# A change to a kernel

A Trainium2 kernel in raw Bass. Each change is traced through the code before it is run; then its result is given, and at the end why.

## The inputs

From the reference program:

~~~python
kernel_name = 'mk_seq_postln_d1_jaxref_r8_d150b4'
~~~

The reference program's inputs, by name, type and shape:

~~~text
L0_attn_x: float32 [16, 512, 128]
L0_attn_gamma: float32 [128]
L0_attn_w_q: float32 [128, 128]
L0_attn_w_kv: float32 [128, 256]
L0_attn_w_out: float32 [128, 128]
L0_ffn_w1_w: float32 [512, 128]
L0_ffn_w1_s: float32 [512]
L0_ffn_w2_w: float32 [512, 128]
L0_ffn_w2_s: float32 [512]
L0_ffn_h1_w: float32 [512, 512]
L0_ffn_h1_s: float32 [512]
L0_ffn_h2_w: float32 [512, 512]
L0_ffn_h2_s: float32 [512]
L0_ffn_w3_w: float32 [128, 512]
L0_ffn_w3_s: float32 [128]
~~~

## The kernel

This version passes the check below. Parts that the changes do not touch are left out, as marked.

~~~python
from contextlib import ExitStack
import concourse.bass as bass
from concourse import mybir
F32 = mybir.dt.float32
F32R = mybir.dt.float32r
ALU = mybir.AluOpType
ACT = mybir.ActivationFunctionType
AX = mybir.AxisListType
P = 128
H, DH = 8, 16
MAIN, PROD8, ONE, LIN = 128, 128, 136, 137
FEAT, DUP, HEAD = 153, 153, 160
SIG, DEN = 16, 17
VS = DH + 1
KV = P + H * VS
REST = FEAT - MAIN
LN_EPS, DEN_EPS, NORM_EPS = 1e-5, 1e-5, 1e-12
FRONT, MIDDLE, FFN, TAIL = range(4)
RING = (
    ("stateT", MIDDLE, 0), ("restT", MIDDLE, 1), ("xT", FRONT, 2), ("acc0", MIDDLE, 0), ("acc1", MIDDLE, 1),
    ("kv0", FRONT, 3), ("kv1", FRONT, 2), ("kv2", FRONT, 3), ("kv3", FRONT, 2), ("qT", FRONT, 0), ("out", MIDDLE, 1),
    ("sq0", FRONT, 2), ("sq1", FRONT, 1), ("rest0", FRONT, 3), ("sq2", FRONT, 0), ("sq3", FRONT, 2), ("sq4", FRONT, 1),
    ("rest1", FRONT, 3), ("sq5", FRONT, 0), ("sq6", FRONT, 2), ("state", FRONT, 1), ("sq7", FRONT, 3))
FPS = (
    ("a0", FFN, 0), ("b0", FFN, 1), ("a1", FFN, 2), ("b1", FFN, 3), ("a2", FFN, 0), ("b2", FFN, 1), ("a3", FFN, 2),
    ("b3", FFN, 3), ("yT", TAIL, 0), ("two0", FFN, 1), ("two1", FFN, 2), ("two2", FFN, 3), ("two3", FFN, 0),
    ("three0", FFN, 1), ("three1", FFN, 3), ("three2", FFN, 2), ("x1T", MIDDLE, 0), ("three3", FFN, 1), ("y", FFN, 3))
def is_positive(count):
    return not isinstance(count, int) or count > 0
def bank_of(table, what):
    return next(b for w, _, b in table if w == what)
def writes_before(table, batches, t, what, bank=None):
    if not isinstance(t, int):
        full = max(stage for _, stage, _ in table)
        per_step = sum(bank in (None, b) for _, _, b in table)
        return per_step * (t - full) + writes_before(table, batches, full, what, bank)
    at = [w for w, _, _ in table].index(what)
    return sum(bank in (None, b) and (step < t or n < at) and 0 <= step - stage < batches
               for step in range(t + 1) for n, (_, stage, b) in enumerate(table))
def build(nc, x, w_q, w_kv, w_out, w1t, w2t, h1t, h2t, w3t, scales, consts, sel_d, out):
    B, N, D = x.shape
    HID = w1t.shape[1]
    NT = N // P
    KT = HID // P
    assert D == P and H * DH == P and NT == 4 and KT == 4 and B % 2 == 0
    x_d = x.rearrange("b (p j) d -> b p j d", j=NT)
    out_d = out.rearrange("b (p j) d -> b p j d", j=NT)
    with ExitStack() as ctx:
        def sb(name, shape, dt=F32):
            return ctx.enter_context(nc.sbuf_tensor(name, shape, dt))
        def sem(name):
            return ctx.enter_context(nc.semaphore(name))
        ring = ctx.enter_context(nc.psum_tensor("ring", [P, 4, 512], F32))
        fps = ctx.enter_context(nc.psum_tensor("fps", [P, 4, 512], F32))
# ... lines 55 to 74 left out
        WN = oh2 + KT * HID
        LOADS = (2, 1, 1, 1)
        w_parts = ((0, o3), (o3, oh1), (oh1, oh2), (oh2, WN))
        middle_of_rest = oh1 + 3 * N + 5 * N // 2
        CHECKS = ((0, o3, 0), (o3, oh1, 1), (oh1, oh1 + 3 * N, 2), (oh1 + 3 * N, middle_of_rest, 3),
                  (middle_of_rest, WN, 3))
        w_hi = sb("w_hi", [P, WN], F32R)
        w_raw = sb("w_raw", [P, WN])
        x_b = [sb(f"x_b{p}", [P, NT, D]) for p in range(2)]
        sq = sb("sq", [P, NT, D])
        ss = sb("ss", [P, NT])
        ssc = sb("ssc", [P, NT])
        rn = sb("rn", [P, NT])
        xn = sb("xn", [P, NT, D])
        xnT_hi = sb("xnT_hi", [P, N], F32R)
        xnT_lo = sb("xnT_lo", [P, N], F32R)
        v_one = sb("v_one", [P, NT, H, 2 * DH])
# ... lines 92 to 94 left out
        qT = [sb(f"qT{g}", [P, N], F32R) for g in range(2)]
# ... lines 96 to 116 left out
        z, o_b = (gate_zo[:, n * N:(n + 1) * N].rearrange("p (j d) -> p j d", j=NT) for n in (2, 3))
# ... lines 118 to 127 left out
        sel_ready = sem("sel_ready")
        qkv_w_loaded, w_out_loaded = sem("qkv_w_loaded"), sem("w_out_loaded")
        ffn_w_loaded = [sem(f"ffn_w_loaded{n}") for n in range(4)]
        x_loaded = [sem(f"x_loaded{p}") for p in range(2)]
        stored = sem("stored")
        consts_set = sem("consts_set")
        qkv_w_ready = sem("qkv_w_ready")
# ... lines 135 to 137 left out
        sq_ready, ss_ready, ssc_ready, rn_ready, xn_ready = (
            sem(n) for n in ("sq_ready", "ss_ready", "ssc_ready", "rn_ready", "xn_ready"))
        x_hi_ready, q_hi_ready, q_lo_ready = sem("x_hi_ready"), sem("q_hi_ready"), sem("q_lo_ready")
        ring_full = sem("ring_full")
        ring_free = [sem(f"ring_free{b}") for b in range(4)]
# ... lines 143 to 157 left out
        def peeled(step, t):
            step(t, t % 2, *(0 <= t - stage < B for stage in range(4)))
        def steps_from_2(eng, step):
            peeled(step, 2)
            with eng.Fori(0, B // 2 - 2) as r:
                for half in range(2):
                    step(2 * r + 3 + half, (1 + half) % 2, True, True, True, True)
            for t in range(B - 1, B + 3):
                peeled(step, t)
        def written(table, t, what):
            return writes_before(table, B, t, what) + 1
        def read(table, t, what):
            return writes_before(table, B, t, what, bank_of(table, what)) + 1
        def is_step(t, n):
            return isinstance(t, int) and t == n
# ... lines 173 to 178 left out
        def low_bits(a, b):
            return w_raw[:, a:b].bitcast(mybir.dt.uint16).rearrange("p (n two) -> p n two", two=2)[:, :, 0]
# ... lines 181 to 186 left out
            return eng.tensor_tensor(out, fixed, moved, ALU.mult)
        @block.sync
        def _(sp):
            sp.dma_start(x_b[0][:, :, :], x_d[0]).then_inc(x_loaded[0], 16)
            sp.dma_start(w_qkv_raw[:, 0:2 * P], w_kv).then_inc(qkv_w_loaded, 16)
            sp.dma_start(w_qkv_raw[:, 2 * P:], w_q).then_inc(qkv_w_loaded, 16)
            def load_ffn_weights(part, *weights):
                for o, w in weights:
                    k, n = w.shape[0] // P, w.shape[1]
                    sp.dma_start(w_raw[:, o:o + k * n].rearrange("p (k n) -> p k n", k=k),
                                 w.rearrange("(k p) n -> p k n", p=P)).then_inc(ffn_w_loaded[part], 16)
            def step(t, par, front, middle, ffn, tail):
                if front and not is_step(t, B - 1):
                    if middle:
                        sp.wait_ge(ring_free[bank_of(RING, "out")], read(RING, t, "out"))
                    sp.dma_start(x_b[1 - par][:, :, :],
                                 x_d[bass.ds(t + 1, 1)].rearrange("b p j d -> (b p) j d")
                                 ).then_inc(x_loaded[1 - par], 16)
                if tail:
                    sp.wait_ge(out_ready, t - 2)
                    sp.dma_start(out_d[bass.ds(t - 3, 1)].rearrange("b p j d -> (b p) j d"), o_b[:, :, :])\
                        .then_inc(stored, 16)
            load_ffn_weights(0, (o1, w1t), (o2, w2t))
            load_ffn_weights(1, (o3, w3t))
            sp.dma_start(sel_raw[:, :], sel_d).then_inc(sel_loaded, 16)
            peeled(step, 0)
            load_ffn_weights(2, (oh1, h1t))
            load_ffn_weights(3, (oh2, h2t))
            sp.dma_start(w_o[:, :], w_out).then_inc(w_out_loaded, 16)
            peeled(step, 1)
            steps_from_2(sp, step)
            sp.wait_ge(stored, 16 * B)
        @block.tensor
        def _(pe):
            def bank_wait(table, free, t, what):
                before = read(table, t, what) - 1
                if is_positive(before):
                    pe.wait_ge(free[bank_of(table, what)], before)
            def transpose_x(t):
                pe.wait_ge(xn_ready, t + 1)
                bank_wait(RING, ring_free, t, "xT")
                for j in range(NT):
                    mm = nc.tensor.transpose(ring[:, bank_of(RING, "xT"), j * P:(j + 1) * P], xn[:, j, :], ident)
                mm.then_inc(ring_full, 1)
                if is_step(t, 0):
                    keep_busy(256)
                    keep_busy(256)
            def project_kv(t, j):
                if j == 0:
                    pe.wait_ge(ring_free[bank_of(RING, "xT")], read(RING, t, "xT"))
                    if is_step(t, 0):
                        pe.wait_ge(qkv_w_ready, 7)
                bank_wait(RING, ring_free, t, f"kv{j}")
                for n, (x_part, w_part) in enumerate(((xnT_hi, w_qkv_hi), (xnT_hi, w_qkv_lo), (xnT_lo, w_qkv_hi))):
                    mm = nc.tensor.matmul(ring[:, bank_of(RING, f"kv{j}"), 0:KV], x_part[:, j * P:(j + 1) * P],
                                          w_part[:, 0:KV], start=(n == 0), stop=(n == 2))
                mm.then_inc(ring_full, 1)
            def project_q(t):
                bank_wait(RING, ring_free, t, "qT")
                for n, (x_part, w_part) in enumerate(((xnT_hi, w_qkv_hi), (xnT_hi, w_qkv_lo), (xnT_lo, w_qkv_hi))):
                    mm = nc.tensor.matmul(ring[:, bank_of(RING, "qT"), :], w_part[:, KV:], x_part[:, :],
                                          start=(n == 0), stop=(n == 2))
                mm.then_inc(ring_full, 1)
            def wait_q_lo(t, g):
                if g == 0:
# ... lines 252 to 282 left out
            def transpose_state(t):
                pe.wait_ge(ring_free[bank_of(RING, "state")], read(RING, t - 1, "state"))
                bank_wait(RING, ring_free, t, "stateT")
                for g in range(2):
                    mm = nc.tensor.transpose(ring[:, bank_of(RING, "stateT"), g * P:(g + 1) * P],
                                             st[:, g, 0:MAIN], ident)
                mm.then_inc(ring_full, 1)
            def transpose_rest(t):
                pe.wait_ge(st_rest_ready, t)
                bank_wait(RING, ring_free, t, "restT")
                nc.tensor.transpose(ring[:, bank_of(RING, "restT"), 0:P],
                                    st_rest[:, :, :, :].rearrange("p g j f -> p (g j f)"), ident).then_inc(ring_full, 1)
# ... lines 295 to 335 left out
            def layer1(t, m, in_full):
                for what, o in ((f"a{m}", o1), (f"b{m}", o2)):
                    bank_wait(FPS, f_free, t, what)
                    if what == "a0":
                        pe.wait_ge(f_free[bank_of(FPS, "x1T")], read(FPS, t - 1, "x1T"))
                    product(bank_of(FPS, what), o + m * P, x1T[0][:, :], x1T[1][:, :], True, True, in_full)\
                        .then_inc(f_full, 1)
# ... lines 343 to 357 left out
            def layer2(t, m, tiles, in_full):
                hidden(t, f"two{m}", oh1, HID, 0, None, m, tiles, in_full)
            def layer3(t, m, tiles, in_full):
                hidden(t, f"three{m}", oh2, HID, 1, "two", m, tiles, in_full)
# ... lines 362 to 370 left out
            def steps_with(in_full):
                def step(t, par, front, middle, ffn, tail):
# ... lines 373 to 393 left out
                    if middle:
                        transpose_state(t)
                        transpose_rest(t)
                    if front:
                        transpose_x(t)
                    if ffn:
                        layer1(t, 2, in_full)
                        layer1(t, 3, in_full)
# ... lines 402 to 471 left out
            def keep_busy(columns):
                ones = v_one[:, :, :, :].rearrange("p j h e -> p (j h e)")
                nc.tensor.matmul(fps[:, 0, 0:columns], ones[:, 0:P], ones[:, 0:columns], start=True, stop=True)
# ... lines 475 to 503 left out
                steps_from_2(pe, steps_with(False))
        @block.scalar
        def _(act):
            def square(t, par):
                act.wait_ge(x_loaded[par], 8 * (t + 2 - par))
                if is_positive(t):
                    act.wait_ge(ss_ready, t)
                nc.scalar.activation(sq[:, :, :], x_b[par][:, :, :], ACT.Square).then_inc(sq_ready, 1)
            def ring_copy(t, what, out, in_, scale=1.0, last=True):
                act.wait_ge(ring_full, written(RING, t, what))
                op = nc.scalar.activation(out, in_, ACT.Copy, scale=scale)
                if last:
                    op.then_inc(ring_free[bank_of(RING, what)], 1)
            def x_hi(t):
                act.wait_ge(ring_full, written(RING, t, "xT"))
                nc.scalar.activation(xnT_hi[:, :], ring[:, bank_of(RING, "xT"), :], ACT.Copy).then_inc(x_hi_ready, 1)
            def copy_kv(t, j):
                bank = ring[:, bank_of(RING, f"kv{j}"), :]
                k = bank[:, 0:P].rearrange("p (h e) -> p h e", e=DH)
                v = bank[:, P:KV].rearrange("p (h e) -> p h e", e=VS)
                ring_copy(t, f"kv{j}", phi_k[:, j, :, LIN:LIN + DH], k, last=False)
                ring_copy(t, f"kv{j}", phi_k[:, j, :, DUP:HEAD], k[:, :, 0:HEAD - DUP], last=False)
                ring_copy(t, f"kv{j}", v_one[:, j, :, 0:VS], v)
            def copy_q(t):
                act.wait_ge(ring_full, written(RING, t, "qT"))
                bank = ring[:, bank_of(RING, "qT"), :]
                nc.scalar.activation(qT[0][0:64, :], bank[0:64, :], ACT.Copy).then_inc(q_hi_ready, 1)
                nc.scalar.activation(qT[1][64:P, :], bank[64:P, :], ACT.Copy).then_inc(q_hi_ready, 1)
            def square_sums(t, *tiles):
                for f in tiles:
                    act.wait_ge(ring_full, written(RING, t, f"sq{f}"))
                    bank = bank_of(RING, f"sq{f}")
                    nc.scalar.activation(phiT[:, f, :], ring[:, bank, :], ACT.Square).then_inc(ring_free[bank], 1)
            def square_rest(t, g):
                bank = bank_of(RING, f"rest{g}")
                act.wait_ge(ring_full, written(RING, t, f"rest{g}"))
                nc.scalar.activation(restq[g][:, :], ring[:, bank, :], ACT.Square, bias=shift_c)\
                    .then_inc(ring_free[bank], 1)
# ... lines 542 to 544 left out
            def weights_low_bits(n):
                a, b, part = CHECKS[n]
                for loaded in range(1, part + 1):
                    act.wait_ge(ffn_w_loaded[loaded], 16 * LOADS[loaded])
                if n > 1:
                    act.wait_ge(lo_sums_ready, n - 1)
                unused = hid[1][1][:, :, :].rearrange("p k n -> p (k n)")
                nc.scalar.activation(unused[:, 0:b - a], low_bits(a, b), ACT.Copy, accum_out=lo_sums[:, n:n + 1])\
                    .then_inc(lo_sums_ready, 1)
# ... lines 554 to 556 left out
            def load_table(function, source=half_c):
                nc.scalar.activation(table_use[:, :], source, function)
            def silu(t, m):
                act.wait_ge(f_full, written(FPS, t, f"a{m}"))
                if m >= 2:
                    act.wait_ge(f_free[bank_of(FPS, f"b{m - 2}")], read(FPS, t, f"b{m - 2}"))
                nc.scalar.activation(gate[:, m % 2, :], fps[:, bank_of(FPS, f"a{m}"), :], ACT.Silu,
                                     scale=s1_c[:, m:m + 1]).then_inc(f_free[bank_of(FPS, f"a{m}")], 1)
# ... lines 565 to 567 left out
            def gelu(t, layer, m):
                what = f"{('two', 'three')[layer]}{m}"
                act.wait_ge(f_full, written(FPS, t, what))
                scale = (hs1_c, hs2_c)[layer][:, m:m + 1]
                bank = bank_of(FPS, what)
                nc.scalar.activation(hid[1 - layer][0][:, m, :], fps[:, bank, :], ACT.Gelu, scale=scale)\
                    .then_inc(gelu_hi_ready, 1)
                nc.scalar.activation(fps[:, bank, :], fps[:, bank, :], ACT.Gelu, scale=scale)\
                    .then_inc(gelu_ready, 1)
            def copy_y(t):
                act.wait_ge(f_full, written(FPS, t, "y"))
                nc.scalar.activation(yT[:, :], fps[:, bank_of(FPS, "y"), :], ACT.Copy, scale=s3_c)\
                    .then_inc(f_free[bank_of(FPS, "y")], 1)
            def step(t, par, front, middle, ffn, tail):
                if is_step(t, 2):
                    square_sums(1, 2)
                    silu(t, 0)
                    square_sums(1, 3)
                    silu(t, 1)
                    square(2, 0)
                    square_sums(1, 4)
                    square_rest(1, 1)
                    square_sums(1, 5, 6)
# ... lines 591 to 600 left out
                if middle:
                    ring_copy(t, "stateT", w_main[:, :], ring[:, bank_of(RING, "stateT"), 0:2 * P], half_c)
                    ring_copy(t, "restT", w_rest[:, :], ring[:, bank_of(RING, "restT"), 0:P])
                if front:
                    x_hi(t)
                if is_step(t, 0):
                    act.wait_ge(sel_loaded, 16)
                    nc.scalar.activation(sel[:, :], sel_raw[:, :], ACT.Copy).then_inc(sel_ready, 1)
                if is_step(t, 1):
                    weights_low_bits(3)
# ... lines 611 to 626 left out
                    copy_q(t)
                if front:
                    copy_kv(t, 3)
                if ffn:
                    gelu(t, 0, 0)
                    gelu(t, 0, 1)
                if front and not is_step(t, 0):
                    copy_q(t)
                if ffn:
                    gelu(t, 0, 2)
                    gelu(t, 0, 3)
                if is_step(t, 1):
                    load_table(ACT.Silu)
                if front:
                    square_sums(t, 0, 1)
                if ffn:
# ... lines 643 to 648 left out
                    square_sums(t, 2)
                if ffn:
                    gelu(t, 1, 1)
                if front and not is_step(t, 1) and not is_step(t, B - 1):
                    square(t + 1, 1 - par)
                if front and not is_step(t, 1):
                    square_sums(t, 3)
                if ffn:
# ... lines 657 to 670 left out
                if middle and not is_step(t, 1):
                    load_table(ACT.Silu)
            act.dma_start(col[:, :], scales).then_inc(scales_loaded, 16)
            act.dma_start(const[:, :], consts).then_inc(consts_loaded, 16)
            act.wait_ge(consts_set, 1)
            load_table(ACT.Square, v_one[:, 0, 0, 0:1])
            square(0, 0)
            weights_low_bits(1)
            act.wait_ge(consts_loaded, 16)
            peeled(step, 0)
            peeled(step, 1)
            act.wait_ge(scales_loaded, 16)
            steps_from_2(act, step)
        @block.vector
        def _(dve):
            def sum_squares(t):
                dve.wait_ge(sq_ready, t + 1)
                nc.vector.tensor_reduce(ss[:, :], sq[:, :, :], AX.X, ALU.add).then_inc(ss_ready, 1)
                dve.wait_ge(ss_ready, t + 1)
                if is_positive(t):
                    dve.wait_ge(rn_ready, t)
                nc.vector.tensor_scalar(ssc[:, :], ss[:, :], NORM_EPS ** 2, 1.0 / D, ALU.max, ALU.mult)\
                    .then_inc(ssc_ready, 1)
            def phi_k_main(t, j):
                dve.wait_ge(ring_free[bank_of(RING, f"kv{j}")], read(RING, t, f"kv{j}"))
                products(nc.vector, j).then_inc(phi_k_ready, 1)
            def x_lo(t):
                bank = bank_of(RING, "xT")
                dve.wait_ge(x_hi_ready, t + 1)
                nc.vector.tensor_tensor(xnT_lo[:, :], ring[:, bank, :], xnT_hi[:, :].bitcast(F32), ALU.subtract)\
                    .then_inc(ring_free[bank], 1)
            def q_lo(t, *groups):
                bank = bank_of(RING, "qT")
                if 0 in groups:
                    dve.wait_ge(q_hi_ready, 2 * t + 1)
                    nc.vector.tensor_tensor(qT[0][64:P, :], ring[0:64, bank, :], qT[0][0:64, :].bitcast(F32),
                                            ALU.subtract).then_inc(q_lo_ready, 1)
                if 1 in groups:
                    dve.wait_ge(q_hi_ready, 2 * t + 2)
                    nc.vector.tensor_tensor(qT[1][0:64, :], ring[64:P, bank, :], qT[1][64:P, :].bitcast(F32),
                                            ALU.subtract).then_inc(ring_free[bank], 1)
            def normalise(t):
                for g in range(2):
                    bank = bank_of(RING, f"acc{g}")
                    dve.wait_ge(ring_full, written(RING, t, f"acc{g}"))
                    nc.vector.transpose(num_tok[:, g * N:(g + 1) * N], ring[:, bank, :]).then_inc(ring_free[bank], 1)
                num = num_tok.rearrange("p (g b e) -> p g b e", g=2, e=32)
# ... lines 718 to 728 left out
            def norm_scale(n, sm, mv2, rs, s_mv, s_rs, dst, ready):
                dve.wait_ge(s_mv, n + 1)
                dve.wait_ge(s_rs, n + 1)
                for j in range(NT):
                    op = nc.vector.tensor_scalar(dst[:, j, :], sm[:, j, :], mv2[:, j, 0:1], rs[:, j:j + 1],
                                                 ALU.subtract, ALU.mult)
                op.then_inc(ready, 1)
            def sum_x1(t, par):
                bank = bank_of(RING, "out")
                dve.wait_ge(ring_full, written(RING, t, "out"))
                nc.vector.tensor_tensor(x1p[:, :, :].rearrange("p j d -> p (j d)"),
                                        x_b[par][:, :, :].rearrange("p j d -> p (j d)"), ring[:, bank, :],
                                        ALU.add).then_inc(ring_free[bank], 1)
                dve.wait_ge(ring_free[bank], read(RING, t, "out"))
                for j in range(NT):
                    nc.vector.bn_stats(stats[:, j, :], x1p[:, j, :])
                dve.drain()
                for j in range(NT):
                    op = nc.vector.bn_aggr(mv[:, j, :], stats[:, j, :])
                op.then_inc(mv_ready, 1)
                dve.wait_ge(mv_ready, t)
                nc.vector.tensor_scalar(veps[:, :], mv[:, :, 1], LN_EPS, None, ALU.add).then_inc(veps_ready, 1)
            def sum_z(t, par):
                bank = bank_of(FPS, "yT")
                if is_positive(t - 3):
                    dve.wait_ge(out_ready, t - 3)
                dve.wait_ge(f_full, written(FPS, t, "yT"))
                nc.vector.tensor_tensor(z[:, :, :].rearrange("p j d -> p (j d)"),
                                        x1[par][:, :, :].rearrange("p j d -> p (j d)"), fps[:, bank, :],
# ... lines 758 to 767 left out
            def x1_lo(t):
                bank = bank_of(FPS, "x1T")
                dve.wait_ge(x1hi_ready, t)
                nc.vector.tensor_tensor(x1T[1][:, :], fps[:, bank, :], x1T[0][:, :].bitcast(F32),
                                        ALU.subtract).then_inc(f_free[bank], 1)
            def gate_mult(t, m):
                a, b = f"a{m}", f"b{m}"
                dve.wait_ge(f_full, written(FPS, t, b))
                dve.wait_ge(f_free[bank_of(FPS, a)], read(FPS, t, a))
                nc.vector.scalar_tensor_tensor(out=h32[:, m, :], in0=fps[:, bank_of(FPS, b), :],
                                               scalar=s2_c[:, m:m + 1], in1=gate[:, m % 2, :], op0=ALU.mult,
                                               op1=ALU.mult).then_inc(f_free[bank_of(FPS, b)], 1)
            def gate_lo(t, m):
                dve.wait_ge(hi_ready, KT * (t - 2) + m + 1)
                nc.vector.tensor_tensor(hid[0][1][:, m, :], h32[:, m, :], hid[0][0][:, m, :].bitcast(F32),
                                        ALU.subtract).then_inc(split_ready, 1)
            def gelu_tile(t, layer, m):
                bank = bank_of(FPS, f"{('two', 'three')[layer]}{m}")
                hi, lo = hid[1 - layer][0][:, m, :], hid[1 - layer][1][:, m, :]
                dve.wait_ge(gelu_ready, 2 * KT * (t - 2) + KT * layer + m + 1)
                nc.vector.tensor_tensor(lo, fps[:, bank, :], hi.bitcast(F32), ALU.subtract)\
                    .then_inc(f_free[bank], 1)
            def step(t, par, front, middle, ffn, tail):
                if ffn:
                    gate_mult(t, 0)
                    gate_mult(t, 1)
                if is_step(t, 2):
                    sum_squares(2)
                if front:
                    x_lo(t)
                if ffn:
                    gate_lo(t, 0)
                    gate_mult(t, 2)
# ... lines 801 to 805 left out
                    normalise(t)
                if tail:
                    sum_z(t, 1 - par)
                if ffn:
                    gelu_tile(t, 0, 0)
                if front:
                    phi_k_main(t, 0)
                if ffn:
                    gelu_tile(t, 0, 1)
                if front:
                    q_lo(t, 0, 1)
                if ffn:
                    gelu_tile(t, 0, 2)
                if middle:
                    sum_x1(t, 1 - par)
                if ffn:
                    gelu_tile(t, 0, 3)
                if front:
                    phi_k_main(t, 1)
                if ffn:
                    gelu_tile(t, 1, 0)
                if middle:
# ... lines 828 to 835 left out
                    gelu_tile(t, 1, 2)
                if middle:
                    x1_lo(t)
                if front and not is_step(t, B - 1):
                    sum_squares(t + 1)
                if ffn:
                    gelu_tile(t, 1, 3)
                if tail:
# ... lines 844 to 846 left out
            def square_sums(t, f):
                bank = bank_of(RING, f"sq{f}")
                dve.wait_ge(ring_full, written(RING, t, f"sq{f}"))
                nc.vector.tensor_copy(phiT[:, f, :], ring[:, bank, :]).then_inc(sum_copied, 1)
                dve.wait_ge(sum_copied, 1)
                nc.vector.tensor_tensor(phiT[:, f, :], phiT[:, f, :], ring[:, bank, :], ALU.mult)\
                    .then_inc(ring_free[bank], 1)
            def first_step():
                x_lo(0)
# ... lines 856 to 865 left out
            def second_step():
# ... lines 867 to 873 left out
                nc.vector.tensor_reduce(lo_sum[:, :], fps[0:1, 3, 0:len(CHECKS)], AX.X, ALU.add)\
                    .then_inc(lo_sum_ready, 1)
                phi_k_main(1, 0)
                sum_x1(1, 0)
                q_lo(1, 0)
                norm_scale(0, x1p, mv, rstd, mv_ready, rstd_ready, x1[0], x1_ready)
                q_lo(1, 1)
                x1_lo(1)
                phi_k_main(1, 1)
                phi_k_main(1, 2)
                phi_k_main(1, 3)
# ... lines 885 to 887 left out
            w_v = w_qkv[:, P:KV].rearrange("p (h e) -> p h e", e=VS)
            nc.vector.tensor_scalar(w_qkv[:, 0:P], w_qkv_raw[:, 0:P], gam_c, None, ALU.mult).then_inc(qkv_w_ready, 1)
            nc.vector.tensor_scalar(w_v[:, :, 0:DH], w_qkv_raw[:, P:2 * P].rearrange("p (h e) -> p h e", e=DH), gam_c,
                                    None, ALU.mult).then_inc(qkv_w_ready, 1)
            nc.vector.tensor_scalar(w_qkv[:, KV:], w_qkv_raw[:, 2 * P:], gam_c, DH ** -0.5, ALU.mult, ALU.mult)\
                .then_inc(qkv_w_ready, 1)
# ... lines 894 to 896 left out
            dve.wait_ge(qkv_w_ready, 4)
            nc.vector.tensor_scalar(w_v[:, :, SIG], w_sum[:, :], 0.5, None, ALU.mult).then_inc(qkv_w_ready, 1)
            dve.wait_ge(qkv_w_ready, 5)
            nc.vector.tensor_copy(w_qkv_hi[:, :], w_qkv[:, :]).then_inc(qkv_w_ready, 1)
# ... lines 901 to 905 left out
            steps_from_2(dve, step)
        @block.gpsimd
        def _(pool):
            def normed_x(t, par):
                pool.wait_ge(ssc_ready, t + 1)
                nc.gpsimd.tensor_tensor(rn[:, :], ssc[:, :], neg_half, ALU.pow).then_inc(rn_ready, 1)
                pool.wait_ge(rn_ready, t + 1)
                if is_positive(t):
                    pool.wait_ge(ring_full, written(RING, t - 1, "xT"))
                nc.gpsimd.tensor_tensor(xn[:, :, :], x_b[par][:, :, :],
                                        rn[:, :].unsqueeze(2).to_broadcast([P, NT, D]), ALU.mult)\
                    .then_inc(xn_ready, 1)
            def k_small(t, pair):
                j0 = 2 * pair
                for j in (j0, j0 + 1):
                    pool.wait_ge(ring_free[bank_of(RING, f"kv{j}")], read(RING, t, f"kv{j}"))
                if is_positive(2 * t + pair):
                    pool.wait_ge(k_small_ready, 2 * t + pair)
                k = phi_k[:, j0:j0 + 2, :, LIN:LIN + DH]
                half_sum, ones = (v_one[:, j0:j0 + 2, :, n] for n in (SIG, DEN))
                nc.gpsimd.tensor_tensor(k_half[:, :, :], half_sum, neg_half[:, 0:2].unsqueeze(2).to_broadcast([P, 2, H]),
                                        ALU.subtract).then_inc(k_half_ready, 1)
                nc.gpsimd.tensor_tensor(phi_k[:, j0:j0 + 2, :, ONE], ones, half_sum, ALU.subtract)
                pool.wait_ge(k_half_ready, 2 * t + pair + 1)
                nc.gpsimd.tensor_tensor(k_mid[:, :, :, :], k, k_half[:, :, :].unsqueeze(3).to_broadcast([P, 2, H, DH]),
                                        ALU.subtract).then_inc(k_mid_ready, 1)
                nc.gpsimd.tensor_tensor(phi_k[:, j0:j0 + 2, :, PROD8:PROD8 + 8], k[:, :, :, 0:8], k[:, :, :, 8:16],
                                        ALU.mult)
                pool.wait_ge(k_mid_ready, 2 * t + pair + 1)
                nc.gpsimd.tensor_tensor(phi_k[:, j0:j0 + 2, :, 0:DH], k, k_mid[:, :, :, :], ALU.mult)\
                    .then_inc(k_small_ready, 1)
            def spread_rest(t):
                pool.wait_ge(ring_free[bank_of(RING, "state")], read(RING, t - 1, "state"))
                nc.gpsimd.tensor_tensor(st_rest[:, :, :, 0:REST],
                                        st[:, :, MAIN:FEAT].unsqueeze(2).to_broadcast([P, 2, 2, REST]),
                                        mask_rest.unsqueeze(1).to_broadcast([P, 2, 2, REST]), ALU.mult)\
                    .then_inc(st_rest_ready, 1)
            def inv_std(n, var_ready, var, rs, rs_ready):
                pool.wait_ge(var_ready, n + 1)
                nc.gpsimd.tensor_tensor(rs[:, :], var[:, :], neg_half[:, :], ALU.pow).then_inc(rs_ready, 1)
            def step(t, par, front, middle, ffn, tail):
                if middle:
                    spread_rest(t)
                if front:
                    k_small(t, 0)
                if tail:
                    inv_std(t - 3, zveps_ready, zveps, zrstd, zrstd_ready)
                if front:
                    k_small(t, 1)
                if middle:
                    inv_std(t - 1, veps_ready, veps, rstd, rstd_ready)
                if front and not is_step(t, B - 1):
                    normed_x(t + 1, 1 - par)
            nc.gpsimd.memset(v_one[:, :, :, :], 1.0)
            nc.gpsimd.memset(st_rest[:, :, :, :], 0.0).then_inc(consts_set, 1)
            pool.wait_ge(consts_loaded, 16)
            normed_x(0, 0)
            peeled(step, 0)
            spread_rest(1)
            k_small(1, 0)
            inv_std(0, veps_ready, veps, rstd, rstd_ready)
            pool.wait_ge(x1_ready, 1)
            k_small(1, 1)
            normed_x(2, 0)
            steps_from_2(pool, step)
def kernel(**inputs):
    import numpy as _np
    import concourse.bacc as _bacc
    from concourse import mybir as _mybir
    from concourse.bass_utils import run_bass_kernel_spmd as _run
    a = {k: _np.ascontiguousarray(v) for k, v in inputs.items()}
    data = {
        "x": a["L0_attn_x"], "w_q": a["L0_attn_w_q"], "w_kv": a["L0_attn_w_kv"], "w_out": a["L0_attn_w_out"],
    }
    by_half = data["w_q"].reshape(128, 2, 2, 2, DH).transpose(0, 2, 1, 3, 4)
    data["w_q"] = _np.ascontiguousarray(by_half.reshape(128, 128))
    data["w_out"] = _np.ascontiguousarray(data["w_out"].reshape(2, 4, DH, 128).transpose(1, 0, 2, 3).reshape(128, 128))
    for name in ("w1", "w2", "h1", "h2", "w3"):
        data[name] = _np.ascontiguousarray(a[f"L0_ffn_{name}_w"].T)
# ... lines 985 to 1002 left out
    arrays, args = {}, []
    for name, arr in data.items():
        arrays[f"in_{name}"] = arr
        args.append(nc.dram_tensor(f"in_{name}", arr.shape, _mybir.dt.from_np(arr.dtype), kind="ExternalInput").ap())
    args.append(nc.dram_tensor("out_0", data["x"].shape, _mybir.dt.float32, kind="ExternalOutput").ap())
    build(nc, *args)
    r = _run(nc, [arrays], core_ids=[0])
    return r.results[0]["out_0"]
~~~

## The check

Each version is built for the chip and then run in the instruction-level simulator with its race detector on. The run must end, and the outputs must be finite and agree with the reference within bounds. A version can fail by a data race, a semaphore race, a deadlock, NaN or inf, wrong values, a read of memory that it has not written, or a refusal by the build. The simulator fills memory that was never written with NaN and refuses most reads of bytes that still belong to an earlier tile. The race detector takes semaphore waits and drains, with what follows from them, as order. Queue order serves between TensorE's matmuls and transposes, except in the row-tile case below; on another engine it does not order a compute instruction's write after an earlier compute instruction's read, whatever the distance. It also counts as data races, when nothing orders them, two engines on one PSUM bank and 32-partition quadrant, reads included; two matmuls from different row tiles of one tiling mode into one bank and quadrant; and two Pool instructions in which different Q7 cores both read or both write the same 16 partitions, the cores being counted from each operand's start partition. A wait on an engine's compute instruction covers its earlier compute instructions. Most reads of SBUF or PSUM bytes last written under another tensor's name are refused, padding included.

## Change 1, to the kernel above

~~~diff
--- before.py
+++ after.py
@@ -25,26 +25,30 @@
     ("a0", FFN, 0), ("b0", FFN, 1), ("a1", FFN, 2), ("b1", FFN, 3), ("a2", FFN, 0), ("b2", FFN, 1), ("a3", FFN, 2),
     ("b3", FFN, 3), ("yT", TAIL, 0), ("two0", FFN, 1), ("two1", FFN, 2), ("two2", FFN, 3), ("two3", FFN, 0),
     ("three0", FFN, 1), ("three1", FFN, 3), ("three2", FFN, 2), ("x1T", MIDDLE, 0), ("three3", FFN, 1), ("y", FFN, 3))
+FIRST_ONLY = {"xT": 2}
 def is_positive(count):
     return not isinstance(count, int) or count > 0
 def bank_of(table, what):
     return next(b for w, _, b in table if w == what)
 def writes_before(table, batches, t, what, bank=None):
     if not isinstance(t, int):
-        full = max(stage for _, stage, _ in table)
-        per_step = sum(bank in (None, b) for _, _, b in table)
+        full = max([stage for _, stage, _ in table] + [FIRST_ONLY.get(w, 0) for w, _, _ in table])
+        per_step = sum(bank in (None, b) and w not in FIRST_ONLY for w, _, b in table)
         return per_step * (t - full) + writes_before(table, batches, full, what, bank)
     at = [w for w, _, _ in table].index(what)
-    return sum(bank in (None, b) and (step < t or n < at) and 0 <= step - stage < batches
-               for step in range(t + 1) for n, (_, stage, b) in enumerate(table))
-def build(nc, x, w_q, w_kv, w_out, w1t, w2t, h1t, h2t, w3t, scales, consts, sel_d, out):
+    return sum(bank in (None, b) and (step < t or n < at) and 0 <= step - stage < FIRST_ONLY.get(w, batches)
+               for step in range(t + 1) for n, (w, stage, b) in enumerate(table))
+def build(nc, x, xT, w_q, w_kv, w_out, w1t, w2t, h1t, h2t, w3t, scales, consts, sel_d, rn_rows, out):
     B, N, D = x.shape
     HID = w1t.shape[1]
     NT = N // P
     KT = HID // P
     assert D == P and H * DH == P and NT == 4 and KT == 4 and B % 2 == 0
     x_d = x.rearrange("b (p j) d -> b p j d", j=NT)
-    out_d = out.rearrange("b (p j) d -> b p j d", j=NT)
+    x_res_d = x.rearrange("b (j p) d -> b p j d", j=NT)
+    out_d = out.rearrange("b (j p) d -> b p j d", j=NT)
+    rn_d = rn_rows.rearrange("(p j) -> p j", j=NT)
+    rn_all = bass.AP(rn_rows.tensor, rn_rows.offset, [[0, P], [1, N]])
     with ExitStack() as ctx:
         def sb(name, shape, dt=F32):
             return ctx.enter_context(nc.sbuf_tensor(name, shape, dt))
@@ -80,11 +84,15 @@
                   (middle_of_rest, WN, 3))
         w_hi = sb("w_hi", [P, WN], F32R)
         w_raw = sb("w_raw", [P, WN])
-        x_b = [sb(f"x_b{p}", [P, NT, D]) for p in range(2)]
+        x_nrm = sb("x_nrm", [P, NT, D])
+        x_res = sb("x_res", [P, NT, D])
         sq = sb("sq", [P, NT, D])
         ss = sb("ss", [P, NT])
         ssc = sb("ssc", [P, NT])
         rn = sb("rn", [P, NT])
+        rn_row = sb("rn_row", [P, N])
+        x_cols = sb("x_cols", [P, N])
+        x_scaled = sb("x_scaled", [P, N])
         xn = sb("xn", [P, NT, D])
         xnT_hi = sb("xnT_hi", [P, N], F32R)
         xnT_lo = sb("xnT_lo", [P, N], F32R)
@@ -128,7 +136,9 @@
         sel_ready = sem("sel_ready")
         qkv_w_loaded, w_out_loaded = sem("qkv_w_loaded"), sem("w_out_loaded")
         ffn_w_loaded = [sem(f"ffn_w_loaded{n}") for n in range(4)]
-        x_loaded = [sem(f"x_loaded{p}") for p in range(2)]
+        nrm_loaded, x1_nrm_loaded, res_loaded = sem("nrm_loaded"), sem("x1_nrm_loaded"), sem("res_loaded")
+        cols_loaded, rn_stored, rn_row_loaded = sem("cols_loaded"), sem("rn_stored"), sem("rn_row_loaded")
+        x_scaled_ready, x_lo_ready = sem("x_scaled_ready"), sem("x_lo_ready")
         stored = sem("stored")
         consts_set = sem("consts_set")
         qkv_w_ready = sem("qkv_w_ready")
@@ -187,7 +197,7 @@
             return eng.tensor_tensor(out, fixed, moved, ALU.mult)
         @block.sync
         def _(sp):
-            sp.dma_start(x_b[0][:, :, :], x_d[0]).then_inc(x_loaded[0], 16)
+            sp.dma_start(x_nrm[:, :, :], x_d[0]).then_inc(nrm_loaded, 16)
             sp.dma_start(w_qkv_raw[:, 0:2 * P], w_kv).then_inc(qkv_w_loaded, 16)
             sp.dma_start(w_qkv_raw[:, 2 * P:], w_q).then_inc(qkv_w_loaded, 16)
             def load_ffn_weights(part, *weights):
@@ -195,13 +205,35 @@
                     k, n = w.shape[0] // P, w.shape[1]
                     sp.dma_start(w_raw[:, o:o + k * n].rearrange("p (k n) -> p k n", k=k),
                                  w.rearrange("(k p) n -> p k n", p=P)).then_inc(ffn_w_loaded[part], 16)
+            def load_norm_parts(n):
+                sp.wait_ge(sq_ready, n)
+                sp.dma_start(x_nrm[:, :, :], x_d[bass.ds(n, 1)].rearrange("b p j d -> (b p) j d"))\
+                    .then_inc(nrm_loaded, 16)
+            def load_cols(n):
+                if is_positive(n - 2):
+                    sp.wait_ge(x_scaled_ready, n - 2)
+                sp.dma_start(x_cols[:, :], xT[bass.ds(n, 1)].rearrange("b d n -> (b d) n")).then_inc(cols_loaded, 16)
+            def spread_norms(n):
+                sp.wait_ge(rn_ready, n + 1)
+                sp.dma_start(rn_d, rn[:, :]).then_inc(rn_stored, 16)
+                sp.wait_ge(rn_stored, 16 * (n - 1))
+                sp.dma_start(rn_row[:, :], rn_all).then_inc(rn_row_loaded, 16)
+            def load_residual(n):
+                if is_positive(n):
+                    sp.wait_ge(ring_free[bank_of(RING, "out")], read(RING, n, "out"))
+                sp.dma_start(x_res[:, :, :], x_res_d[bass.ds(n, 1)].rearrange("b p j d -> (b p) j d"))\
+                    .then_inc(res_loaded, 16)
             def step(t, par, front, middle, ffn, tail):
                 if front and not is_step(t, B - 1):
-                    if middle:
-                        sp.wait_ge(ring_free[bank_of(RING, "out")], read(RING, t, "out"))
-                    sp.dma_start(x_b[1 - par][:, :, :],
-                                 x_d[bass.ds(t + 1, 1)].rearrange("b p j d -> (b p) j d")
-                                 ).then_inc(x_loaded[1 - par], 16)
+                    if not is_step(t, 1):
+                        load_norm_parts(t + 1)
+                    load_cols(t + 1)
+                    if not is_step(t, 1):
+                        spread_norms(t + 1)
+                if front:
+                    load_residual(t)
+                if is_step(t, 1):
+                    spread_norms(2)
                 if tail:
                     sp.wait_ge(out_ready, t - 2)
                     sp.dma_start(out_d[bass.ds(t - 3, 1)].rearrange("b p j d -> (b p) j d"), o_b[:, :, :])\
@@ -209,10 +241,13 @@
             load_ffn_weights(0, (o1, w1t), (o2, w2t))
             load_ffn_weights(1, (o3, w3t))
             sp.dma_start(sel_raw[:, :], sel_d).then_inc(sel_loaded, 16)
-            peeled(step, 0)
+            sp.dma_start(o_b[:, :, :], x_d[1]).then_inc(x1_nrm_loaded, 16)
             load_ffn_weights(2, (oh1, h1t))
             load_ffn_weights(3, (oh2, h2t))
+            load_residual(0)
             sp.dma_start(w_o[:, :], w_out).then_inc(w_out_loaded, 16)
+            sp.wait_ge(xn_ready, 1)
+            sp.dma_start(x_nrm[:, :, :], x_d[2]).then_inc(nrm_loaded, 16)
             peeled(step, 1)
             steps_from_2(sp, step)
             sp.wait_ge(stored, 16 * B)
@@ -232,7 +267,9 @@
                     keep_busy(256)
                     keep_busy(256)
             def project_kv(t, j):
-                if j == 0:
+                if j == 0 and not is_step(t, 0) and not is_step(t, 1):
+                    pe.wait_ge(x_lo_ready, t - 1)
+                elif j == 0:
                     pe.wait_ge(ring_free[bank_of(RING, "xT")], read(RING, t, "xT"))
                     if is_step(t, 0):
                         pe.wait_ge(qkv_w_ready, 7)
@@ -394,8 +431,8 @@
                     if middle:
                         transpose_state(t)
                         transpose_rest(t)
-                    if front:
-                        transpose_x(t)
+                    if is_step(t, 0):
+                        transpose_x(0)
                     if ffn:
                         layer1(t, 2, in_full)
                         layer1(t, 3, in_full)
@@ -504,11 +541,17 @@
                 steps_from_2(pe, steps_with(False))
         @block.scalar
         def _(act):
-            def square(t, par):
-                act.wait_ge(x_loaded[par], 8 * (t + 2 - par))
+            def square(t):
+                if is_step(t, 1):
+                    act.wait_ge(x1_nrm_loaded, 16)
+                elif is_step(t, 0):
+                    act.wait_ge(nrm_loaded, 16)
+                else:
+                    act.wait_ge(nrm_loaded, 16 * t)
                 if is_positive(t):
                     act.wait_ge(ss_ready, t)
-                nc.scalar.activation(sq[:, :, :], x_b[par][:, :, :], ACT.Square).then_inc(sq_ready, 1)
+                nc.scalar.activation(sq[:, :, :], o_b if is_step(t, 1) else x_nrm[:, :, :], ACT.Square)\
+                    .then_inc(sq_ready, 1)
             def ring_copy(t, what, out, in_, scale=1.0, last=True):
                 act.wait_ge(ring_full, written(RING, t, what))
                 op = nc.scalar.activation(out, in_, ACT.Copy, scale=scale)
@@ -516,7 +559,9 @@
                     op.then_inc(ring_free[bank_of(RING, what)], 1)
             def x_hi(t):
                 act.wait_ge(ring_full, written(RING, t, "xT"))
-                nc.scalar.activation(xnT_hi[:, :], ring[:, bank_of(RING, "xT"), :], ACT.Copy).then_inc(x_hi_ready, 1)
+                nc.scalar.activation(xnT_hi[:, :].rearrange("c (p j) -> c j p", j=NT),
+                                     ring[:, bank_of(RING, "xT"), :].rearrange("c (j p) -> c j p", j=NT), ACT.Copy)\
+                    .then_inc(x_hi_ready, 1)
             def copy_kv(t, j):
                 bank = ring[:, bank_of(RING, f"kv{j}"), :]
                 k = bank[:, 0:P].rearrange("p (h e) -> p h e", e=DH)
@@ -584,7 +629,6 @@
                     silu(t, 0)
                     square_sums(1, 3)
                     silu(t, 1)
-                    square(2, 0)
                     square_sums(1, 4)
                     square_rest(1, 1)
                     square_sums(1, 5, 6)
@@ -601,7 +645,7 @@
                 if middle:
                     ring_copy(t, "stateT", w_main[:, :], ring[:, bank_of(RING, "stateT"), 0:2 * P], half_c)
                     ring_copy(t, "restT", w_rest[:, :], ring[:, bank_of(RING, "restT"), 0:P])
-                if front:
+                if is_step(t, 0) or is_step(t, 1):
                     x_hi(t)
                 if is_step(t, 0):
                     act.wait_ge(sel_loaded, 16)
@@ -627,6 +671,8 @@
                     copy_q(t)
                 if front:
                     copy_kv(t, 3)
+                if ffn and front and not is_step(t, B - 1):
+                    square(t + 1)
                 if ffn:
                     gelu(t, 0, 0)
                     gelu(t, 0, 1)
@@ -636,6 +682,7 @@
                     gelu(t, 0, 2)
                     gelu(t, 0, 3)
                 if is_step(t, 1):
+                    square(2)
                     load_table(ACT.Silu)
                 if front:
                     square_sums(t, 0, 1)
@@ -649,8 +696,8 @@
                     square_sums(t, 2)
                 if ffn:
                     gelu(t, 1, 1)
-                if front and not is_step(t, 1) and not is_step(t, B - 1):
-                    square(t + 1, 1 - par)
+                if is_step(t, 0):
+                    square(1)
                 if front and not is_step(t, 1):
                     square_sums(t, 3)
                 if ffn:
@@ -674,7 +721,7 @@
             act.dma_start(const[:, :], consts).then_inc(consts_loaded, 16)
             act.wait_ge(consts_set, 1)
             load_table(ACT.Square, v_one[:, 0, 0, 0:1])
-            square(0, 0)
+            square(0)
             weights_low_bits(1)
             act.wait_ge(consts_loaded, 16)
             peeled(step, 0)
@@ -697,7 +744,9 @@
             def x_lo(t):
                 bank = bank_of(RING, "xT")
                 dve.wait_ge(x_hi_ready, t + 1)
-                nc.vector.tensor_tensor(xnT_lo[:, :], ring[:, bank, :], xnT_hi[:, :].bitcast(F32), ALU.subtract)\
+                by_tile = xnT_hi[:, :].bitcast(F32).rearrange("c (p j) -> c j p", j=NT)
+                nc.vector.tensor_tensor(xnT_lo[:, :].rearrange("c (p j) -> c j p", j=NT),
+                                        ring[:, bank, :].rearrange("c (j p) -> c j p", j=NT), by_tile, ALU.subtract)\
                     .then_inc(ring_free[bank], 1)
             def q_lo(t, *groups):
                 bank = bank_of(RING, "qT")
@@ -733,11 +782,12 @@
                     op = nc.vector.tensor_scalar(dst[:, j, :], sm[:, j, :], mv2[:, j, 0:1], rs[:, j:j + 1],
                                                  ALU.subtract, ALU.mult)
                 op.then_inc(ready, 1)
-            def sum_x1(t, par):
+            def sum_x1(t):
                 bank = bank_of(RING, "out")
+                dve.wait_ge(res_loaded, 16 * t)
                 dve.wait_ge(ring_full, written(RING, t, "out"))
                 nc.vector.tensor_tensor(x1p[:, :, :].rearrange("p j d -> p (j d)"),
-                                        x_b[par][:, :, :].rearrange("p j d -> p (j d)"), ring[:, bank, :],
+                                        x_res[:, :, :].rearrange("p j d -> p (j d)"), ring[:, bank, :],
                                         ALU.add).then_inc(ring_free[bank], 1)
                 dve.wait_ge(ring_free[bank], read(RING, t, "out"))
                 for j in range(NT):
@@ -791,10 +841,6 @@
                 if ffn:
                     gate_mult(t, 0)
                     gate_mult(t, 1)
-                if is_step(t, 2):
-                    sum_squares(2)
-                if front:
-                    x_lo(t)
                 if ffn:
                     gate_lo(t, 0)
                     gate_mult(t, 2)
@@ -806,21 +852,21 @@
                     normalise(t)
                 if tail:
                     sum_z(t, 1 - par)
+                if front and not is_step(t, B - 1):
+                    sum_squares(t + 1)
                 if ffn:
                     gelu_tile(t, 0, 0)
-                if front:
-                    phi_k_main(t, 0)
-                if ffn:
                     gelu_tile(t, 0, 1)
                 if front:
                     q_lo(t, 0, 1)
                 if ffn:
                     gelu_tile(t, 0, 2)
                 if middle:
-                    sum_x1(t, 1 - par)
+                    sum_x1(t)
                 if ffn:
                     gelu_tile(t, 0, 3)
                 if front:
+                    phi_k_main(t, 0)
                     phi_k_main(t, 1)
                 if ffn:
                     gelu_tile(t, 1, 0)
@@ -836,8 +882,6 @@
                     gelu_tile(t, 1, 2)
                 if middle:
                     x1_lo(t)
-                if front and not is_step(t, B - 1):
-                    sum_squares(t + 1)
                 if ffn:
                     gelu_tile(t, 1, 3)
                 if tail:
@@ -874,10 +918,11 @@
                 nc.vector.tensor_reduce(lo_sum[:, :], fps[0:1, 3, 0:len(CHECKS)], AX.X, ALU.add)\
                     .then_inc(lo_sum_ready, 1)
                 phi_k_main(1, 0)
-                sum_x1(1, 0)
+                sum_x1(1)
                 q_lo(1, 0)
                 norm_scale(0, x1p, mv, rstd, mv_ready, rstd_ready, x1[0], x1_ready)
                 q_lo(1, 1)
+                sum_squares(2)
                 x1_lo(1)
                 phi_k_main(1, 1)
                 phi_k_main(1, 2)
@@ -906,15 +951,28 @@
             steps_from_2(dve, step)
         @block.gpsimd
         def _(pool):
-            def normed_x(t, par):
+            def norm_of_x(t):
                 pool.wait_ge(ssc_ready, t + 1)
+                if is_positive(t - 2):
+                    pool.wait_ge(rn_stored, 16 * (t - 2))
                 nc.gpsimd.tensor_tensor(rn[:, :], ssc[:, :], neg_half, ALU.pow).then_inc(rn_ready, 1)
+            def normed_x(t, x_part):
+                norm_of_x(t)
                 pool.wait_ge(rn_ready, t + 1)
                 if is_positive(t):
                     pool.wait_ge(ring_full, written(RING, t - 1, "xT"))
-                nc.gpsimd.tensor_tensor(xn[:, :, :], x_b[par][:, :, :],
-                                        rn[:, :].unsqueeze(2).to_broadcast([P, NT, D]), ALU.mult)\
+                nc.gpsimd.tensor_tensor(xn[:, :, :], x_part, rn[:, :].unsqueeze(2).to_broadcast([P, NT, D]), ALU.mult)\
                     .then_inc(xn_ready, 1)
+            def normed_cols(t):
+                pool.wait_ge(cols_loaded, 16 * (t - 1))
+                pool.wait_ge(rn_row_loaded, 16 * (t - 1))
+                pool.wait_ge(ring_full, written(RING, t - 1, "qT"))
+                nc.gpsimd.tensor_tensor(xnT_hi[:, :], x_cols[:, :], rn_row[:, :], ALU.mult).then_inc(x_hi_ready, 1)
+                nc.gpsimd.tensor_tensor(x_scaled[:, :], x_cols[:, :], rn_row[:, :], ALU.mult).then_inc(x_scaled_ready, 1)
+                pool.wait_ge(x_scaled_ready, t - 1)
+                pool.wait_ge(x_hi_ready, t + 1)
+                nc.gpsimd.tensor_tensor(xnT_lo[:, :], x_scaled[:, :], xnT_hi[:, :].bitcast(F32), ALU.subtract)\
+                    .then_inc(x_lo_ready, 1)
             def k_small(t, pair):
                 j0 = 2 * pair
                 for j in (j0, j0 + 1):
@@ -947,26 +1005,29 @@
                 if middle:
                     spread_rest(t)
                 if front:
+                    normed_cols(t)
                     k_small(t, 0)
                 if tail:
                     inv_std(t - 3, zveps_ready, zveps, zrstd, zrstd_ready)
+                if front and not is_step(t, B - 1):
+                    norm_of_x(t + 1)
                 if front:
                     k_small(t, 1)
                 if middle:
                     inv_std(t - 1, veps_ready, veps, rstd, rstd_ready)
-                if front and not is_step(t, B - 1):
-                    normed_x(t + 1, 1 - par)
             nc.gpsimd.memset(v_one[:, :, :, :], 1.0)
             nc.gpsimd.memset(st_rest[:, :, :, :], 0.0).then_inc(consts_set, 1)
             pool.wait_ge(consts_loaded, 16)
-            normed_x(0, 0)
-            peeled(step, 0)
+            normed_x(0, x_nrm[:, :, :])
+            k_small(0, 0)
+            k_small(0, 1)
+            normed_x(1, o_b)
             spread_rest(1)
             k_small(1, 0)
             inv_std(0, veps_ready, veps, rstd, rstd_ready)
             pool.wait_ge(x1_ready, 1)
             k_small(1, 1)
-            normed_x(2, 0)
+            norm_of_x(2)
             steps_from_2(pool, step)
 def kernel(**inputs):
     import numpy as _np
@@ -975,8 +1036,9 @@
     from concourse.bass_utils import run_bass_kernel_spmd as _run
     a = {k: _np.ascontiguousarray(v) for k, v in inputs.items()}
     data = {
-        "x": a["L0_attn_x"], "w_q": a["L0_attn_w_q"], "w_kv": a["L0_attn_w_kv"], "w_out": a["L0_attn_w_out"],
+        "x": a["L0_attn_x"], "xT": None, "w_q": a["L0_attn_w_q"], "w_kv": a["L0_attn_w_kv"], "w_out": a["L0_attn_w_out"],
     }
+    data["xT"] = _np.ascontiguousarray(data["x"].transpose(0, 2, 1))
     by_half = data["w_q"].reshape(128, 2, 2, 2, DH).transpose(0, 2, 1, 3, 4)
     data["w_q"] = _np.ascontiguousarray(by_half.reshape(128, 128))
     data["w_out"] = _np.ascontiguousarray(data["w_out"].reshape(2, 4, DH, 128).transpose(1, 0, 2, 3).reshape(128, 128))
@@ -1004,6 +1066,7 @@
     for name, arr in data.items():
         arrays[f"in_{name}"] = arr
         args.append(nc.dram_tensor(f"in_{name}", arr.shape, _mybir.dt.from_np(arr.dtype), kind="ExternalInput").ap())
+    args.append(nc.dram_tensor("rn_rows", [512], _mybir.dt.float32).ap())
     args.append(nc.dram_tensor("out_0", data["x"].shape, _mybir.dt.float32, kind="ExternalOutput").ap())
     build(nc, *args)
     r = _run(nc, [arrays], core_ids=[0])
~~~

### Trace

1. The diff, hunk by hunk.
 - Table: `FIRST_ONLY = {"xT": 2}`; `writes_before` counts xT (RING bank 2) for batches 0 and 1 only.
 - `build`: new `xT`, `rn_rows`; `x_res_d` and `out_d` become "(j p)"; views `rn_d`, `rn_all`.
 - SBUF: `x_b` becomes `x_nrm` and `x_res`; `rn_row`, `x_cols`, `x_scaled` are added.
 - Semaphores: `x_loaded` is replaced by eight others.
 - SP: `load_norm_parts`, `load_cols`, `spread_norms`, `load_residual`; x[1] goes into `o_b`, x[2] into `x_nrm`.
 - PE: `project_kv` waits on `x_lo_ready` from batch 2; `transpose_x` only at step 0 in this `step`.
 - ACT: `square` uses the new buffers and moves; `x_hi` only at steps 0 and 1, with permuted columns.
 - DVE: `x_lo` permuted and out of `step`; `sum_x1` reads `x_res`; `sum_squares` and `phi_k_main(t, 0)` move.
 - Pool: `norm_of_x`, `normed_cols`; `normed_x` only for 0 and 1.
 - Host: `xT` input and `rn_rows` scratch in DRAM.

2. Do the ring counts still agree? At t=2, bank 2 counts xT in steps 0 and 1 only. `full` for RING is max(1, 2)=2, so the symbolic base includes both, and `per_step` excludes xT. Each later step adds kv1, kv3, sq0, sq3, sq6, all still freed. FPS keeps `full`=3. The counts agree.

3. Token order. `rn[p, j]` belongs to token 4p+j; `rn_d` stores it at 4p+j; `rn_all` spreads the 512 values to every partition; `x_cols[d, n]` has natural order. Batches 0 and 1: transposed column j*128+p goes to column 4p+j through "c (p j) -> c j p", for hi and lo alike. Tile j of `xnT` is then tokens 128j+p, which `x_res_d` and `out_d` match. The state sums over all tokens, so its tile order is immaterial.

4. `x_nrm` counts. x[0] gives 16, x[2] 32, `load_norm_parts(3)` 48. `square(2)` waits 32, `square(3)` 48. Load 2 waits `xn_ready` 1, which follows `square(0)` and the Pool read. Load 3 waits `sq_ready` 3, so `square(2)` has finished reading. In a middle step t=5, load 6 waits `sq_ready` 6, which is `square(5)`. `sq` itself is guarded by `ss_ready`. Closed.

5. `o_b` as the home of x[1]. `square(1)` waits `x1_nrm_loaded` 16; Pool's `normed_x(1, o_b)` waits `ssc_ready` 2, which follows that square. The bytes are written under the same name that is read. The next printed use is as output at t=3, behind `kv` of batch 1. Lines 96 to 116 and 118 to 127 are left out, so no other early user of the slice is visible.

6. The DRAM bounce for n=2: SP waits `rn_ready` 3, stores, waits `rn_stored` 16, loads `rn_row`. The Trainium skill says the queue does not order a DMA that reads an earlier DMA's bytes; the semaphore wait supplies it. For n=3, can the new store overtake the old load? SP waits `rn_ready` 4, from Pool's `norm_of_x(3)`, queued after `normed_cols(2)`, which waited `rn_row_loaded` 16. So load 2 has landed, and Pool's reads of `rn_row` are covered too. `rn` is rewritten for batch 3 after `rn_stored` 16, for batch 4 after 32. Closed.

7. `x_cols`: load 2 needs no wait; load 3 waits `x_scaled_ready` 1, the second reader in `normed_cols(2)`, which covers the hi instruction. `cols_loaded` is waited at 16 for t=2 and 16(B-2) for t=B-1; loads 2 to B-1 give exactly that.

8. `xnT_hi`, `xnT_lo`, `x_scaled`. Pool at t waits the PE's qT of t-1, after kv(t-1), and that kv had waited on the old lo. So PE reads and Pool's own earlier lo read are ordered. `x_hi_ready` is 2 after ACT's two copies; Pool makes it 3 at t=2 and waits t+1=3. Both RAW waits before lo are present. Operands are SBUF, 128 partitions, same cores; no PSUM on GpSimd.

9. Does removing DVE's `x_lo(t)` lose an order on `ss`? The reduce of batch t+1 writes `ss` after the scalar op of batch t read it. The reduce waits `sq_ready` t+2; ACT's square comes after `copy_kv(t, 3)`, hence PE kv(t), `x_lo_ready`, `rn_row_loaded`, `rn_ready` and `ssc_ready` t+1. Closed through the chain. For batch 2, the kv(1) chain serves the same way.

10. Does removing `normed_x(t+1)` expose `v_one` and `phi_k`, which Pool reads in `k_small(t)`? `copy_kv(t+1)` follows PE kv(t+1), which follows `normed_cols(t+1)`, queued after `k_small(t, 1)`. Closed.

11. `x_res`: load 0 makes 16, `sum_x1(1)` waits 16; load 1 waits its `out` release, then 32 serves `sum_x1(2)`. At t=B-1 load B-1 is issued, and `sum_x1(B)` waits 16B. Counts agree.

12. Cycle search at step t. ACT `square(t+1)` needs load t+1, which SP issues first in step t after `sq_ready` t+1 of the step before. DVE `sum_squares(t+1)` needs that square; Pool `norm_of_x(t+1)` needs DVE; SP `spread_norms(t+1)` needs Pool, and only then `load_residual(t)`, needed by `sum_x1(t+1)`. `sum_x1(t)` uses the load of SP step t-1. `copy_kv(t, 3)` needs PE kv, fed by Pool's `normed_cols(t)` from the preceding step's row. At step 1 SP issues `load_residual(1)` before `spread_norms(2)`; DVE runs `sum_x1(1)` before `sum_squares(2)`, which fits. No cycle in the printed lines; PE order is partly left out.

13. Is step 1's transposition lost on the PE? `transpose_x(1)` must be issued in lines 402 to 503, which are left out; Pool and DVE visibly have a special second step. Not decidable from print.

14. Host order: `x, xT, w_q...`, then `rn_rows`, then `out_0`, matching `build`. Growth is 6 KiB per partition for three 2 KiB tensors; the full total cannot be formed.

15. One shape question: "b p j d -> (b p) j d" on `x_res_d` and `out_d` merges b with stride 65536 and p with stride 128, count 128, product 16384. Before, product and b stride agreed. Here b has size 1, so its stride is never walked and the merged view is well defined. Whether the builder admits that merge is not settled by any line; it is a residual risk, not a finding.

16. Forecast: no fault established. The riskiest new access is the reuse of `rn_rows` and `rn_row`, closed by `sp.wait_ge(rn_ready, n + 1)` behind Pool's wait on `rn_row_loaded`. Left-out PE lines and the size-1 merge keep some doubt. A pass is expected.

Verdict before the run: it passes the check (chance of passing: 75 in 100).

### Result

The version passed the check. It also gave the right result on a Trainium2 chip.

## Why change 1 passed

A near version failed with a data race:

~~~text
PsumBankConflict: PSUM bank conflict (core 0): Activation READ(ring) and the earlier PE WRITE(ring) both use PSUM bank 0, partitions 0-31, and nothing orders them: the earlier instruction is PE instruction #335 and engine Activation is only synchronized with PE instructions through #331.
Prior Instruction I-2354 :  PE Matmult out=[dt.float32@ring_set+128:[[2048, 128], [1, 128]]] in=[dt.float32@const_set:[[184, 128], [1, 128]], dt.float32@st_set+153:[[306, 128], [1, 128]]] start_tensor_calc=True stop_tensor_calc=True is_transpose=True tile_size=(128, 128) tile_position=(0, 0)  update:S[ring_full]++1
[cut]
~~~

From that version to this one:

~~~diff
--- before.py
+++ after.py
@@ -33,5 +33,5 @@
 def writes_before(table, batches, t, what, bank=None):
     if not isinstance(t, int):
-        full = max(stage for _, stage, _ in table)
+        full = max([stage for _, stage, _ in table] + [FIRST_ONLY.get(w, 0) for w, _, _ in table])
         per_step = sum(bank in (None, b) and w not in FIRST_ONLY for w, _, b in table)
         return per_step * (t - full) + writes_before(table, batches, full, what, bank)
~~~

Dropping xT from batch 2 on changes the count of PE's `ring_full` increments, and loop waits extrapolate it from a base step. xT stands after stateT and restT in `RING`, so both of its writes precede stateT only from t=2.

`full = max([stage for _, stage, _ in table] + [FIRST_ONLY.get(w, 0) for w, _, _ in table])` makes that base 2. Step 0 has 17 writes, step 1 has 22, so 39 precede stateT at t=2. At t=3 it is 39+21=60, and ACT waits for 61.

The near version's `full = max(stage for _, stage, _ in table)` gives 1 for `RING`. Its base of 17 misses step 1's xT, and 17+2·21=59 makes ACT wait for 60, one short. Step 2's last write, sq7, already meets that.

The message fits: ACT reads bank 0 while unsynchronized with a PE transpose from `st_set+153` into `ring_set+128`, the g=1 half in `transpose_state`, which carries the `ring_full` increment. restT is likely one short too (not run); entries after xT count correctly. The deciding count is in the code; the message and the skill's PSUM page both make the unordered bank access a fault.

The trace in hindsight. The forecast was right. Step 2 decided it: "max(1, 2)=2, so the symbolic base includes both" closes the near version's fault. It recounted only bank 2 and did not work out `ring_full` for stateT, where the short count would appear (60 instead of 61 at t=3); step 16 ranked the `rn_row` reuse as riskier.



Step 13 rested on left-out lines, as did part of steps 5 and 12. The run settles step 15's doubt about the size-1 merge, which the builder accepted, step 14's open space total, and step 13's transposition of batch 1, since the values are right.

To carry over. When a table entry stops being produced after some steps and loop waits extrapolate its count, recount the cumulative wait by hand for entries that precede it in the table, at the first loop step. The base must lie late enough to include every one-off write.
